# A change to a kernel

A Trainium2 kernel in raw Bass. Each change is traced through the code before it is run; then its result is given, and at the end why.

## The inputs

From the reference program:

~~~python
kernel_name = 'mk_prb_d1_jaxref_r8_00d929'
~~~

The reference program's inputs, by name, type and shape:

~~~text
L0_attn_x: float32 [32, 256, 128]
L0_attn_Wq: float32 [128, 128]
L0_attn_bq: float32 [128]
L0_attn_Wk: float32 [128, 128]
L0_attn_bk: float32 [128]
L0_attn_Wv: float32 [128, 128]
L0_attn_bv: float32 [128]
L0_attn_Wm: float32 [128, 128]
L0_attn_bm: float32 [128]
L0_ffn_w_ln1: float32 [128]
L0_ffn_Wq: float32 [128, 1024]
L0_ffn_Wkva: float32 [128, 48]
L0_ffn_Wkvb: float32 [16, 512]
L0_ffn_Wo: float32 [1024, 128]
L0_ffn_w_ln2: float32 [128]
L0_ffn_Wgate: float32 [128, 8]
L0_ffn_expert_bias: float32 [8]
L0_ffn_Wg: float32 [8, 128, 64]
L0_ffn_Wu: float32 [8, 128, 64]
L0_ffn_Wd: float32 [8, 64, 128]
L0_ffn_sWg: float32 [1, 128, 64]
L0_ffn_sWu: float32 [1, 128, 64]
L0_ffn_sWd: float32 [1, 64, 128]
~~~

## The kernel

This version passes the check below. Parts that the changes do not touch are left out, as marked.

~~~python
from contextlib import ExitStack
import numpy as np
import concourse.bass as bass
from concourse import mybir
F32 = mybir.dt.float32
F32R = mybir.dt.float32r
BF16 = mybir.dt.bfloat16
ALU = mybir.AluOpType
ACT = mybir.ActivationFunctionType
AX = mybir.AxisListType
H = 16
D = 128
S = 256
EPS = 1e-5
BIG = -1e30
WIDE = [(0, 0), (0, 2), (0, 4), (0, 6), (1, 4), (1, 6)]
UNITS = [(kt, qt, 8 * hh) for hh in range(2) for kt, qt in ((0, 0), (0, 1), (1, 1))]
class Seen:
    def __init__(self, e):
        self.e, self.had = e, {}
    def wait_ge(self, sem, value):
        if self.had.get(id(sem), 0) < value:
            self.had[id(sem)] = value
            self.e.wait_ge(sem, value)
def bc(ap, n):
    return ap.unsqueeze(1).broadcast_to([ap.shape[0], n, ap.shape[1]])
def bl(ap, n):
    return ap.unsqueeze(len(ap.shape)).broadcast_to([*ap.shape, n])
def build(nc, I, out, NB):
    with ExitStack() as ctx:
        def sb(name, shape, dt=F32):
            return ctx.enter_context(nc.sbuf_tensor(name, shape, dt))
        def sem(name):
            return ctx.enter_context(nc.semaphore(name))
        MX = ctx.enter_context(nc.psum_tensor("psm", [128, 2, 512], F32))
        EX = ctx.enter_context(nc.psum_tensor("pse", [128, 2, 512], F32))
        PV = ctx.enter_context(nc.psum_tensor("psv", [128, 512], F32))
        MISC = [ctx.enter_context(nc.psum_tensor(f"ps{i}", [128, 512], F32)) for i in range(3)]
        xs = sb("xs", [128, 12, 128])
        qsA = [sb(f"qsA{i}", [98, H, S], BF16) for i in range(2)]
        ksA = [sb(f"ksA{i}", [98, H, S], BF16) for i in range(2)]
        qsB = [sb(f"qsB{i}", [128, H, S], F32R) for i in range(2)]
        ks1 = [sb(f"ks1{i}", [98, S], F32R) for i in range(2)]
        ksm = sb("ksm", [128, 4, 128], F32R)
        same = sb("same", [32, S], F32R)
        ks2 = [sb(f"ks2{i}", [98, S], F32R) for i in range(2)]
        vA = [sb(f"vA{i}", [128, 2, H, 9]) for i in range(3)]
        vB = [sb(f"vB{i}", [128, 2, 17]) for i in range(3)]
        PTs = sb("PT", [128, 4, 2, 512])
        PT = [PTs[:, i] for i in range(4)]
        R0 = [sb(f"R0{i}", [128, H, 8]) for i in range(2)]
        R1 = [sb(f"R1{i}", [128, H, 4]) for i in range(2)]
        negm = [sb(f"negm{i}", [128, 32]) for i in range(2)]
        cA = sb("cA", [128, 2, 32], BF16)
        cB = sb("cB", [128, 2, 32], F32R)
        ident = sb("ident", [128, 128])
        identb = sb("identb", [128, 128], BF16)
        maskb = sb("maskb", [128, 128], BF16)
        cs4 = sb("cs4", [128, 3, S])
        kcs = sb("kcs", [96, 2, S])
        wqk = sb("wqk", [128, 2, 256], F32R)
        wvA = sb("wvA", [128, 2, 128], F32R)
        wmA = sb("wmA", [128, 128])
        cols = sb("cols", [128, 5])
        crow = sb("crow", [128, 128])
        wqx = sb("wqx", [128, 2, 768], F32R)
        wkk = sb("wkk", [128, 2, 192], F32R)
        wvo = sb("wvo", [128, 2, 128])
        gw = sb("gw", [128, 8])
        gb = sb("gb", [128, 8])
        pri = sb("pri", [128, 8])
        wgs = sb("wgs", [128, 2, 640], F32R)
        wus = sb("wus", [128, 2, 512], F32R)
        wds = sb("wds", [128, 5, 128])
        selr = sb("selr", [128, 4, 128], F32R)
        half = sb("half", [128, 16])
        xs2 = sb("xs2", [128, 2, 512], F32R)
        xn = [sb(f"xn{i}", [128, 2, 128]) for i in range(4)]
        h1 = sb("h1", [128, 2, 128])
        pA = sb("pA", [128, 3, 2, S], BF16)
        tc_ = sb("tc_", [128, 2, 2, S])
        ts_ = sb("ts_", [128, 2, 2, S])
        fA, rA = ts_[:, 0], ts_[:, 1]
        pB = sb("pB", [128, 2, 3, 2, S], F32R)
        kt_ = sb("kt_", [96, 2, S])
        OT = [sb(f"OT{i}", [128, 512]) for i in range(2)]
        rden = [sb(f"rden{i}", [128, 16]) for i in range(2)]
        AT = sb("AT", [128, 2, 128])
        BT = sb("BT", [128, 2, 256])
        aT = sb("aT", [128, 768])
        x2T = aT[:, 0:512]
        yy = sb("yy", [128, 4, 128])
        zz = [sb(f"zz{i}", [128, 4, 128]) for i in range(2)]
        x2 = sb("x2", [128, 512], F32R)
        x2lo = sb("x2lo", [128, 512], F32R)
        hT = sb("hT", [128, 5, 512])
        th = [sb(f"th{i}", [128, 512]) for i in range(2)]
        cbs = [sb(f"cbs{i}", [128, 512]) for i in range(2)]
        st = sb("st", [128, 8, 6])
        mv = sb("mv", [128, 8, 2])
        sm = sb("sm", [128, 8, 16])
        rt = sb("rt", [128, 12, 4, 8])
        rs = sb("rs", [128, 12, 4])
        ct2 = sb("ct2", [128, 512], F32R)
        chi = sb("chi", [128, 4, 8], F32R)
        sq, dT = th[0], th[1]
        scrA = [nc.dram_tensor(f"scrA{i}", (3, 2, 128, S), BF16).ap() for i in range(2)]
        scrB = [nc.dram_tensor(f"scrB{i}", (12, 128, S), F32).ap() for i in range(2)]
        d_x = [sem(f"d_x{i}") for i in range(3)]
        d_w = [sem(f"d_w{i}") for i in range(4)]
        d_aw, d_ar = ([sem(f"d_a{n}{i}") for i in range(2)] for n in "wr")
        d_a0 = sem("d_a0")
        d_bw = [sem(f"d_bw{i}") for i in range(2)]
        d_br = [[sem(f"d_br{i}{j}") for j in range(2)] for i in range(2)]
        d_mk = sem("d_mk")
        d_c = [sem(f"d_c{i}") for i in range(2)]
        d_o = [sem(f"d_o{i}") for i in range(2)]
        s_mx, s_mr, s_ex, s_pt, s_pv, s_ot = (sem(n) for n in ("s_mx", "s_mr", "s_ex", "s_pt", "s_pv", "s_ot"))
        s_sd = sem("s_sd")
        s_full, s_free = ([sem(f"s_{n}{i}") for i in range(3)] for n in ("full", "free"))
        s_rm, s_cc = sem("s_rm"), sem("s_cc")
        s_st1, s_pw1, s_st2, s_pw2, s_xn, s_xt = (sem(n) for n in ("s_st1", "s_pw1", "s_st2", "s_pw2", "s_xn", "s_xt"))
        s_pa0, s_ra, s_pa1, s_pa2 = (sem(n) for n in ("s_pa0", "s_ra", "s_pa1", "s_pa2"))
        s_pb0, s_tr, s_pb1, s_pb2, s_kt, s_ks, s_km, s_mk = (sem(n) for n in ("s_pb0", "s_tr", "s_pb1", "s_pb2", "s_kt", "s_ks", "s_km", "s_mk"))
        s_y, s_z, s_sq, s_ms, s_x2, s_xl = (sem(n) for n in ("s_y", "s_z", "s_sq", "s_ms", "s_x2", "s_xl"))
        s_dd, s_ee, s_cm, s_th, s_h = (sem(n) for n in ("s_dd", "s_ee", "s_cm", "s_th", "s_h"))
        s_half, s_zq, s_zk, s_k1, s_ksi, s_wa, s_wn, s_wb, s_sa, s_sb = (
            sem(n) for n in ("s_half", "s_zq", "s_zk", "s_k1", "s_ksi", "s_wa", "s_wn", "s_wb", "s_sa", "s_sb"))
        s_bv = sem("s_bv")
        s_v, s_g = sem("s_v"), sem("s_g")
        raw = hT[:, 0].rearrange("p (g c) -> p g c", g=4)
        raw2 = BT[:, 0].rearrange("p (g r) -> p g r", g=4)
        raw3 = PTs[:, 2, 0].rearrange("p (g c) -> p g c", g=4)
        selw = OT[1][0:16].rearrange("p (f m) -> p f m", f=4)
        stage = pB[:].rearrange("p u k a t -> p (u k a t)").bitcast(F32)
        sqk, sx, skk = stage[:, 0:256], stage[:, 256:768], stage[:, 768:960]
        w1, w2 = cols[:, 2:3], cols[:, 3:4]
        TH = (0, 1, 3, 4, 2)
        WQK, WIDB, WX, WKK, WN, WMASK, WV = range(1, 8)
        WGU, WSEL, WD, WGW = 3, 4, 5, 6
        use, turns, ends = {}, [0] * 3, [(-99, 0)] * 3
        def claim(w, now, hold, *task):
            i = ends.index(min(ends))
            assert ends[i][0] <= now, task
            ends[i] = now + hold, len(use)
            use[task] = i, turns[i]
            if turns[i]:
                w.wait_ge(s_free[i], turns[i])
            turns[i] += 1
            return MISC[i], s_full[i]
        def arrived(w, *task):
            i, n = use[task]
            w.wait_ge(s_full[i], n + 1)
            return MISC[i], s_free[i]
        def released(w, *task):
            i, n = use[task]
            w.wait_ge(s_free[i], n + 1)
        def unit(br, b, u):
            return 12 * b + 6 * br + u
        def seeds(g):
            return 2 * (g // 3) + g % 3 // 2
        block = ctx.enter_context(nc.Block())
        @block.tensor
        def _(e):
            w = Seen(e)
            now = 0
            def mm(o, l, r, start, stop):
                return e.matmul(o, l, r, start=start, stop=stop, skip_group_check=True)
            def mm3(o, l, r, start, stop):
                mm(o, l[0], r[0], start, False)
                mm(o, l[0], r[1], False, False)
                return mm(o, l[1], r[0], False, stop)
            def mask(bk, i, start):
                w.wait_ge(s_wa, WMASK)
                return mm(bk[:, i].rearrange("p (h q) -> p h q", h=4), identb[:], bc(maskb[:], 4), start, True)
            def scores(br, b, bk, u, i, K, start):
                s = b % 2
                kt, qt, h0 = UNITS[u]
                keys, queries = slice(128 * kt, 128 * kt + 128), slice(128 * qt, 128 * qt + 128)
                if br == 0:
                    for j in range(4):
                        h = h0 + 4 * i + j
                        t = mm(bk[:, i, 128 * j:128 * j + 128], ksA[s][0:K, h, keys], qsA[s][0:K, h, queries], start and j == 0, True)
                else:
                    o = bk[:, i].rearrange("p (h q) -> p h q", h=4)
                    r = qsB[s][0:K, h0 + 4 * i:h0 + 4 * i + 4, queries]
                    mm(o, ks1[s][0:K, keys], r, start, False)
                    t = mm(o, ks2[s][0:K, keys], r, False, True)
                return t
            def wide_scores(b, u, i):
                s, (kt, q0) = b % 2, WIDE[u]
                keys, queries = slice(128 * kt, 128 * kt + 128), slice(32 * (q0 + i), 32 * (q0 + i) + 32)
                o = MX[:, i].rearrange("p (h q) -> p h q", h=H)
                if kt == q0 // 4:
                    mm(o, ksm[:, (q0 + i) % 4], qsB[s][:, :, queries], True, False)
                else:
                    mm(o, ks1[s][0:96, keys], qsB[s][0:96, :, queries], True, False)
                return mm(o, ks2[s][0:96, keys], qsB[s][0:96, :, queries], False, True)
            def max_unit(br, b, u):
                g = unit(br, b, u)
                if g >= 1:
                    w.wait_ge(s_mr, g)
                if br == 0:
                    if b or u >= 3:
                        w.wait_ge(d_ar[b % 2], 192 * (b // 2 + 1))
                    else:
                        w.wait_ge(d_a0, 192)
                else:
                    for hh in range(2):
                        w.wait_ge(d_br[b % 2][hh], 112 * (b // 2 + 1))
                    w.wait_ge(d_mk, 64)
                    w.wait_ge(s_ks, b + 1)
                    if u not in (2, 3):
                        w.wait_ge(s_km, 2 * b + 1 + u // 4)
                if br == 1:
                    for i in range(2):
                        t = wide_scores(b, u, i)
                else:
                    for i in range(2):
                        t = scores(br, b, MX, u, i, 96, True)
                    if UNITS[u][0] == UNITS[u][1]:
                        for i in range(2):
                            t = mask(MX, i, False)
                t.then_inc(s_mx, 1)
            def exp_unit(br, b, u):
                g = unit(br, b, u)
                if g == 0:
                    for i in range(2):
                        mask(EX, i, True)
                else:
                    w.wait_ge(s_pt, g)
                w.wait_ge(d_c[br], 32 * (b + 1))
                diagonal = UNITS[u][0] == UNITS[u][1]
                for i in range(2):
                    if diagonal and g:
                        w.wait_ge(s_sd, 2 * seeds(g) - 1 + i)
                    t = scores(br, b, EX, u, i, 98, not diagonal)
                t.then_inc(s_ex, 1)
            def pv_half(br, b, hh):
                n = 4 * b + 2 * br + hh
                w.wait_ge(s_pt, 3 * n + 3)
                released(w, ("v", "k2")[br], b)
                w.wait_ge(s_sa, 1)
                if n:
                    w.wait_ge(s_ot, n)
                for u in range(3 * hh, 3 * hh + 3):
                    kt, qt, h0 = UNITS[u]
                    for i in range(8):
                        a, j = divmod(i, 4)
                        v = vA[b % 3][:, kt, h0 + i, :] if br == 0 else vB[b % 3][:, kt, :]
                        c = 256 * a + 128 * qt
                        t = mm(PV[32 * j:32 * j + (9, 17)[br], c:c + 128], v,
                               PT[unit(br, b, u) % 4][:, a, 128 * j:128 * j + 128], u == 3 * hh and a == 0, True)
                t.then_inc(s_pv, 1)
            def join_max(br, b):
                bk, f = claim(w, now, 0, "join", br, b)
                w.wait_ge(s_rm, 2 * b + br + 1)
                e.transpose(bk[:, 0:128], R0[br][:].rearrange("p h q -> p (h q)"), ident[:]).then_inc(f, 1)
            def norm(br, b, hh):
                n = 4 * b + 2 * br + hh
                bk, f = claim(w, now, 0, "norm", br, b, hh)
                w.wait_ge(s_ot, n + 1)
                for qt in range(2):
# ... lines 264 to 277 left out
            def prep_qk(b):
                bk, f = claim(w, now, 0, "qk", b)
                released(w, "x", b)
                w.wait_ge(s_wa, WQK)
                mm3(bk[:, 0:256], [wqk[:, u, 0:128] for u in range(2)], xnT, True, True)
                mm3(bk[:, 256:512], [wqk[:, u, 128:256] for u in range(2)], xnT, False, True).then_inc(f, 1)
            def prep_nope(b):
                bk, f = claim(w, now, 0.5, "np", b)
                w.wait_ge(s_wa, WN)
                mm3(bk[:, 0:256], [wqx[:, u, 0:128] for u in range(2)], h1T, True, True)
                mm3(bk[:, 256:512], [wqx[:, u, 128:256] for u in range(2)], h1T, False, True).then_inc(f, 1)
            def prep_v(b):
                bk, f = claim(w, now, 0, "v", b)
                w.wait_ge(s_wa, WV)
                wv = wvA[:].rearrange("p u c -> p (u c)")
                for i in range(2):
                    for x in range(2):
                        t = mm(bk[:, 256 * i:256 * i + 256], xnT[x][:, 128 * i:128 * i + 128], wv, i == 0 and x == 0, x == 1)
                t.then_inc(f, 1)
            def prep_rope(b, a):
                bk, f = claim(w, now, 0, "rope", a, b)
                w.wait_ge(s_wa, WX)
                mm3(bk[:, 0:256], [wqx[:, u, 256 + 128 * a:384 + 128 * a] for u in range(2)], h1T, True, True)
                mm3(bk[:, 256:512], [wqx[:, u, 512 + 128 * a:640 + 128 * a] for u in range(2)], h1T, False, True).then_inc(f, 1)
            def prep_kk(b):
                bk, f = claim(w, now, 0, "kk", b)
                w.wait_ge(s_wa, WKK)
                mm3(bk[0:96, 0:256], [wkk[:, u, 0:96] for u in range(2)], h1T, True, True)
                mm3(bk[0:96, 256:512], [wkk[:, u, 96:192] for u in range(2)], h1T, False, True).then_inc(f, 1)
            def prep_k2(b):
                bk, f = claim(w, now, 0, "k2", b)
                w.wait_ge(s_kt, b + 1)
                for i in range(2):
                    t = e.transpose(bk[:, 16 * i:16 * i + 16], kt_[0:16, 0, 128 * i:128 * i + 128], ident[0:16, 0:16])
                t.then_inc(f, 1)
# ... lines 313 to 335 left out
            def moe_x(p):
                bk, f = claim(w, now, 0, "mx", p)
                w.wait_ge(s_x2, p + 1)
                for i in range(4):
                    t = e.transpose(bk[:, 128 * i:128 * i + 128], th[0][:, 128 * i:128 * i + 128], ident[:])
                t.then_inc(f, 1)
            def moe_gate(p):
                bk, f = claim(w, now, 0.5, "gate", p)
                released(w, "mx", p)
                w.wait_ge(s_wb, WGW)
                for i in range(4):
                    t = mm(bk[:, 8 * i:8 * i + 8], x2T[:, 128 * i:128 * i + 128], gw[:], i == 0, True)
                t.then_inc(f, 1)
            def moe_c(p):
                bk, f = claim(w, now, 0, "ct", p)
                w.wait_ge(s_cm, p + 1)
                cc = rt[:, 9:11].rearrange("p a i x -> p (a i x)").rearrange("p (i x) -> p i x", i=4)
                for i in range(4):
                    t = e.transpose(bk[0:16, 128 * i:128 * i + 128], cc[:, i, :], ident[:])
                t.then_inc(f, 1)
            def moe_sel(p, f):
                bk, s = claim(w, now, 0, "sel", f, p)
                released(w, "ct", p)
                w.wait_ge(s_wb, WSEL)
                mm(bk[:], selr[:, f, :], ct2[:], True, True).then_inc(s, 1)
            def moe_g(p, f):
                bk, s = claim(w, now, 0, "g", f, p)
                w.wait_ge(s_wb, WGU)
                w.wait_ge(s_xl, p + 1)
                mm3(bk[:], [wgs[:, u, 128 * f:128 * f + 128] for u in range(2)], xx, True, True).then_inc(s, 1)
            def moe_u(p, f):
                bk, s = claim(w, now, 0, "u", f, p)
                mm3(bk[:], [wus[:, u, 128 * f:128 * f + 128] for u in range(2)], xx, True, True).then_inc(s, 1)
            def moe_d(p, fs):
# ... lines 370 to 373 left out
                for f in fs:
                    M = 128 if f < 4 else 64
# ... lines 376 to 383 left out
            def moe_t(p):
                bk, f = claim(w, now, 0, "mt", p)
                released(w, "wd", p)
                for i in range(4):
                    t = e.transpose(bk[:, 128 * i:128 * i + 128], dT[:, 128 * i:128 * i + 128], ident[:])
                t.then_inc(f, 1)
            def setup_wn():
                bk, f = claim(w, now, 0, "wn")
                w.wait_ge(d_w[1], 96)
                for g in range(4):
                    t = mm(bk[:, 64 * g:64 * g + 64], raw[:, g, :], raw2[:, g, :], g == 0, g == 3)
                t.then_inc(f, 1)
            def setup_wvo():
                bk, f = claim(w, now, 1, "wv")
                w.wait_ge(d_w[2], 48)
                w.wait_ge(d_w[3], 192)
                for g in range(4):
                    t = mm(bk[:, 64 * g:64 * g + 64], raw3[:, g, :], raw2[:, g, :], g == 0, g == 3)
                t.then_inc(f, 1)
            def setup_wvt():
                bk, f = claim(w, now, 1, "wvt")
                released(w, "wv")
                for a in range(2):
                    t = e.transpose(bk[:, 128 * a:128 * a + 128], aT[:, 128 * a:128 * a + 128], ident[:])
                t.then_inc(f, 1)
            def setup_row():
                bk, f = claim(w, now, 1, "row")
                w.wait_ge(s_bv, 1)
                mm(bk[:, 0:128], sq[:, 0:128], wmA[:], True, True).then_inc(f, 1)
# ... lines 413 to 423 left out
            for c in range(-1, NB + 3):
# ... lines 425 to 427 left out
                before, body, soon, soon3 = 1 <= c <= NB, 0 <= c < NB, c + 2 < NB, c + 3 < NB
                moe, done = 0 <= p < NB // 2, 1 <= p <= NB // 2
                for k in range(12):
                    now = 12 * c + k
# ... lines 432 to 482 left out
                    if k == 0:
                        if body:
                            join_max(1, c)
                        if even and done:
                            moe_d(p - 1, (1,))
                    if k == 1 and even and done:
                        moe_d(p - 1, (2, 3))
                    if k == 2:
                        if soon:
                            prep_qk(n2)
                        if even and done:
                            moe_t(p - 1)
                    if k == 3 and n1 < NB:
# ... lines 496 to 526 left out
                            moe_u(p, 1)
                        if odd and moe:
                            moe_d(p, (4, 0))
        @block.vector
        def _(e):
            w = Seen(e)
            own = [0]
            def step(i):
                own[0] += 1
                i.then_inc(s_v, 1)
            def after():
                w.wait_ge(s_v, own[0])
            def stats(b):
                c, o = slice(2 * (b % 6), 2 * (b % 6) + 2), 2 * (b % 4)
                w.wait_ge(d_x[b // 2 % 3], 16 * (b // 6 + 1))
                for i in range(2):
                    step(e.bn_stats(st[:, o + i, :], xs[:, 2 * (b % 6) + i, :]))
                    after()
                    step(e.bn_aggr(mv[:, o + i, :], st[:, o + i, :]))
                after()
                step(e.tensor_copy(sm[:, 6, c], mv[:, o:o + 2, 0]))
                e.tensor_scalar(sm[:, 0, c], mv[:, o:o + 2, 1], EPS, None, ALU.add).then_inc(s_st1, 1)
            def stats2(b):
                c, o = slice(2 * (b % 6), 2 * (b % 6) + 2), 2 * (b % 4)
                w.wait_ge(s_pw1, b + 1)
                step(e.tensor_tensor(sm[:, 2, c], sm[:, 1, c], sm[:, 1, c], ALU.mult))
                after()
                step(e.tensor_tensor(sm[:, 3, c], sm[:, 2, c], mv[:, o:o + 2, 1], ALU.mult))
                after()
                e.tensor_scalar(sm[:, 7, c], sm[:, 3, c], EPS, None, ALU.add).then_inc(s_st2, 1)
            def prep_n(b):
                c = slice(2 * (b % 6), 2 * (b % 6) + 2)
                w.wait_ge(s_pw2, 1)
                step(e.tensor_tensor(sm[:, 5, c], sm[:, 1, c], sm[:, 4, c], ALU.mult))
                after()
                for i in range(2):
                    j = 2 * (b % 6) + i
                    e.tensor_scalar(xn[b % 4][:, i, :], xs[:, j, :], sm[:, 6, j:j + 1], sm[:, 1, j:j + 1], ALU.subtract, ALU.mult)
                    t = e.tensor_scalar(h1[:, i, :], xs[:, j, :], sm[:, 6, j:j + 1], sm[:, 5, j:j + 1], ALU.subtract, ALU.mult)
                t.then_inc(s_xn, 1)
            def prep_xlo(b):
                bk, f = arrived(w, "x", b)
                w.wait_ge(s_xt, b + 1)
                e.tensor_tensor(xs2[:, 1], bk[:], xs2[:, 0].bitcast(F32), ALU.subtract).then_inc(f, 1)
            def prep_a0(b):
                released(w, "qk", b)
                if b >= 1:
                    w.wait_ge(d_aw[(b - 1) % 2], 16 * ((b - 1) // 2 + 1))
                e.tensor_copy(pA[:, 0], fA[:]).then_inc(s_pa0, 1)
            def prep_a1(b):
                w.wait_ge(s_ra, b + 1)
                e.tensor_copy(pA[:, 1], rA[:]).then_inc(s_pa1, 1)
            def prep_blo(b):
                bk, f = arrived(w, "np", b)
                w.wait_ge(s_pb0, b + 1)
                e.tensor_tensor(pB[:, 1, 0], bk[:].rearrange("p (a t) -> p a t", a=2), pB[:, 0, 0].bitcast(F32), ALU.subtract).then_inc(f, 1)
            def prep_rope(b, a):
                bk, f = arrived(w, "rope", a, b)
                bk3 = bk[:].rearrange("p (a t) -> p a t", a=2)
                w.wait_ge(d_w[2], 48)
                w.wait_ge(s_pa2, b + 1)
                if b >= 1:
                    w.wait_ge(s_pb2, b)
                e.tensor_tensor(tc_[:, a], bk3, bc(cs4[:, 0], 2), ALU.mult)
                e.tensor_tensor(ts_[:, a, 1], bk3[:, 0, :], cs4[:, 1, :], ALU.mult)
                e.tensor_tensor(ts_[:, a, 0], bk3[:, 1, :], cs4[:, 2, :], ALU.mult).then_inc(f, 1)
            def prep_v(b):
                bk, f = arrived(w, "v", b)
                if b >= 3:
                    w.wait_ge(s_pv, 4 * (b - 2))
                v = bk[:].rearrange("p (i u h d) -> p i h d u", i=2, u=2, h=H)
                e.tensor_reduce(vA[b % 3][:, :, :, 0:8], v, AX.X, ALU.add).then_inc(f, 1)
            def prep_k2(b):
                bk, f = arrived(w, "k2", b)
                if b >= 3:
                    w.wait_ge(s_pv, 4 * (b - 2))
                e.tensor_copy(vB[b % 3][:, :, 0:16], bk[:, 0:32].rearrange("p (a r) -> p a r", a=2)).then_inc(f, 1)
            def prep_kk(b):
                bk, f = arrived(w, "kk", b)
                w.wait_ge(d_w[2], 48)
                if b >= 1:
                    arrived(w, "k2", b - 1)
                    w.wait_ge(s_ks, b)
                e.tensor_tensor(kt_[:, 0:2], bk[0:96, :].rearrange("p (a t) -> p a t", a=2), kcs[:], ALU.mult).then_inc(f, 1)
                released(w, "kk", b)
                e.tensor_tensor(kt_[:, 0], kt_[:, 0], kt_[:, 1], ALU.add).then_inc(s_kt, 1)
            def prep_ks(b):
                s = b % 2
                w.wait_ge(s_kt, b + 1)
                if b >= 2:
                    w.wait_ge(s_ex, unit(1, b - 2, 5) + 1)
                w.wait_ge(s_ksi, s + 1)
                step(e.tensor_copy(ks1[s][0:96, :], kt_[:, 0]))
                after()
                e.tensor_tensor(ks2[s][0:96, :], kt_[:, 0], ks1[s][0:96, :].bitcast(F32), ALU.subtract).then_inc(s_ks, 1)
# ... lines 622 to 633 left out
            def join_max(br, b):
                w.wait_ge(s_mr, unit(br, b, 5) + 1)
                e.tensor_tensor(R0[br][:, :, 4:8], R0[br][:, :, 4:8], R1[br][:], ALU.max).then_inc(s_rm, 1)
            def max_row(br, b):
# ... lines 638 to 646 left out
                e.tensor_tensor(cc[:, 1], negm[br][:], hi, ALU.subtract).then_inc(s_cc, 1)
            def norm(br, b, hh):
                o = (4 * b + 2 * br + hh) % 2
                d = (8, 16)[br]
                bk, f = arrived(w, "norm", br, b, hh)
                v = bk[:].rearrange("p (q h r) -> p q h r", q=2, h=8)
                rd = rden[o][:].rearrange("p (q h) -> p q h", q=2)
# ... lines 654 to 657 left out
                arrived(w, "wv")
                dst = (AT, BT)[br][:].rearrange("p q (h r) -> p q h r", r=d)[:, :, 8 * hh:8 * hh + 8, :]
                e.tensor_tensor(dst, v[:, :, :, 0:d], bl(rd, d), ALU.mult).then_inc(f, 1)
            def tail(b):
                p, o = b // 2, 2 * (b % 2)
# ... lines 663 to 670 left out
            def moe_ms(p):
                w.wait_ge(s_sq, 2 * p + 2)
                e.tensor_scalar(rs[:, 1], rs[:, 0], 1.0 / 128, EPS, ALU.mult, ALU.add).then_inc(s_ms, 1)
            def moe_split(p):
                released(w, "mx", p)
                step(e.tensor_copy(x2[:], x2T))
                after()
                e.tensor_tensor(x2lo[:], x2T, x2[:].bitcast(F32), ALU.subtract).then_inc(s_xl, 1)
# ... lines 679 to 693 left out
            def moe_route2(p):
                after()
                step(e.scalar_tensor_tensor(D2, O1, BIG, DD, ALU.mult, ALU.add))
# ... lines 697 to 709 left out
            def moe_route4(p):
                w.wait_ge(s_ee, p + 1)
                after()
                step(e.tensor_tensor(WW, O2, EE, ALU.mult))
                after()
                step(e.tensor_reduce(rs[:, 7], WW, AX.X, ALU.add))
                after()
                step(e.reciprocal(rs[:, 8], rs[:, 7]))
            def moe_route5(p):
                CC = rt[:, 9:11].rearrange("p a i x -> p (a i x)").rearrange("p (i x) -> p i x", i=4)
# ... lines 720 to 726 left out
            def moe_hg(p, f):
                M = 128 if f < 4 else 64
# ... lines 729 to 738 left out
            def moe_hu(p, f):
                a = th[f % 2][:]
                released(w, "g", f, p)
                bu, fu = arrived(w, "u", f, p)
                e.tensor_tensor(a, a, bu[:], ALU.mult).then_inc(fu, 1)
            def moe_out(p):
                bk, f = arrived(w, "mt", p)
                w.wait_ge(s_z, 2 * p + 2)
                e.tensor_tensor(zz[p % 2][:], bk[:].rearrange("p (i c) -> p i c", i=4), zz[p % 2][:], ALU.add).then_inc(f, 1)
            def split(hi, lo, src):
                step(e.tensor_copy(hi, src))
                after()
                return e.tensor_tensor(lo, src, hi.bitcast(F32), ALU.subtract)
            def setup_qk():
                w.wait_ge(d_w[0], 64)
                split(wqk[:, 0], wqk[:, 1], sqk).then_inc(s_wa, 1)
                e.tensor_copy(identb[:], ident[:]).then_inc(s_wa, 1)
            def setup_stack(i):
                e.memset(ksA[i][:], 0.0).then_inc(s_zk, 1)
                e.memset(ks1[i][96:98, :].bitcast(F32), 1.0)
                e.memset(ks2[i][96:98, :].bitcast(F32), 0.0).then_inc(s_ksi, 1)
# ... lines 760 to 775 left out
            def setup_masks():
                w.wait_ge(d_mk, 32)
                e.tensor_copy(ksm[96:128], zz[0][96:128])
                e.tensor_copy(same[:], zz[1][0:32, 0:2, :].rearrange("p i c -> p (i c)")).then_inc(s_mk, 1)
            def setup_values():
                for i in range(3):
                    e.memset(vA[i][:, :, :, 8:9], 1.0)
                    e.memset(vB[i][:, :, 16:17], 1.0)
                e.memset(PV[:], 0.0).then_inc(s_sa, 1)
            def setup_experts(i):
                w.wait_ge(d_w[3], 192)
                m, f, c = ((wgs[:, :, 512:640], 1, 128), (wgs[:, :, 0:512], 0, 512), (wus, 2, 512))[i]
                v = PT[f // 2][:, f % 2, 0:c]
                step(e.tensor_scalar(v, v, w2, None, ALU.mult))
                after()
                split(m[:, 0], m[:, 1], v).then_inc(s_wb, 1)
# ... lines 792 to 799 left out
            def setup_wvo():
                bk, f = arrived(w, "wv")
                e.tensor_copy(aT[:, 0:256], bk[:, 0:256]).then_inc(f, 1)
            def setup_wvt():
                bk, f = arrived(w, "wvt")
                e.tensor_copy(wvo[:], bk[:, 0:256].rearrange("p (a c) -> p a c", a=2)).then_inc(f, 1)
                e.tensor_copy(sq[:, 0:128], cols[:, 4:5].broadcast_to([128, 128])).then_inc(s_bv, 1)
            def setup_row():
                bk, f = arrived(w, "row")
                e.tensor_tensor(crow[:], bk[:, 0:128], crow[:], ALU.add).then_inc(f, 1)
# ... lines 810 to 827 left out
            for c in range(-1, NB + 3):
                n1, n2, p = c + 1, c + 2, c // 2 - 1
                even, odd = c % 2 == 0, c % 2 == 1
                before, body, soon, soon3 = 1 <= c <= NB, 0 <= c < NB, c + 2 < NB, c + 3 < NB
                moe, done = 0 <= p < NB // 2, 1 <= p <= NB // 2
                for k in range(12):
                    br, u = divmod(k, 6)
                    if k == 0 and odd and moe:
                        moe_hu(p, 1)
                    if k == 1 and body:
                        max_row(1, c)
                    if k == 3 and even and done:
                        moe_out(p - 1)
                    if k == 4:
# ... lines 842 to 905 left out
                            join_max(0, n1)
                        if soon:
                            prep_rope(n2, 0)
                    if k == 6:
                        if even and moe:
                            moe_ms(p)
                        if n1 < NB:
                            max_row(0, n1)
                        if soon3:
                            stats2(n2 + 1)
                    if k == 8:
                        if even and moe:
                            moe_split(p)
                        if odd and moe:
                            moe_hg(p, 2)
                    if k == 9 and even and moe:
                        moe_hg(p, 0)
                        moe_route1(p)
                    if k == 10:
                        if odd and moe:
                            moe_hg(p, 3)
                        if even and moe:
                            moe_route2(p)
                    if k == 11:
                        if n1 < NB:
                            join_max(1, n1)
                        if even and moe:
                            moe_hg(p, 1)
                            moe_route3(p)
        @block.scalar
        def _(e):
            w = Seen(e)
            def prep_x(b):
                bk, f = arrived(w, "x", b)
                if b >= 1:
                    arrived(w, "rope", 1, b - 1)
                    arrived(w, "v", b - 1)
                e.activation(xs2[:, 0], bk[:], ACT.Copy).then_inc(s_xt, 1)
            def prep_qk(b):
                bk, f = arrived(w, "qk", b)
                if b >= 1:
                    w.wait_ge(s_tr, 2 * b)
                e.activation(fA[:, 0, :], bk[:, 0:256], ACT.Identity, bias=cols[:, 0:1])
                e.activation(fA[:, 1, :], bk[:, 256:512], ACT.Identity, bias=cols[:, 1:2]).then_inc(f, 1)
            def prep_nope(b):
                bk, f = arrived(w, "np", b)
                if b >= 1:
                    w.wait_ge(d_bw[(b - 1) % 2], 16 * ((b - 1) // 2 + 1))
                e.activation(pB[:, 0, 0], bk[:].rearrange("p (a t) -> p a t", a=2), ACT.Copy).then_inc(s_pb0, 1)
            def prep_rot(b):
                w.wait_ge(s_tr, 2 * b + 2)
                e.activation(pB[:, 0, 1:3], tc_[:].rearrange("p a x t -> p x a t"), ACT.Copy).then_inc(s_pb1, 1)
            def exp_unit(br, b, u, row):
                g = unit(br, b, u)
                w.wait_ge(s_ex, g + 1)
                if g >= 4:
                    w.wait_ge(s_pv, (g - 4) // 3 + 1)
                else:
                    w.wait_ge(s_wb, WGU)
                    arrived(w, "wv")
                e.activation(PT[g % 4], EX[:], ACT.Exp, scale=(8.0 ** -0.5, 0.125)[br]).then_inc(s_pt, 1)
                if row:
                    max_row(*row)
                if g % 3 and g + 1 < 12 * NB:
                    w.wait_ge(s_pt, g + 1)
                    for i in range(2):
                        e.activation(EX[:, i].rearrange("p (h q) -> p h q", h=4), bc(maskb[:], 4), ACT.Copy).then_inc(s_sd, 1)
            def evict(br, b, hh):
                n = 4 * b + 2 * br + hh
                w.wait_ge(s_pv, n + 1)
                if n >= 2:
                    m = n - 2
                    arrived(w, "norm", m // 2 % 2, m // 4, m % 2)
                else:
                    w.wait_ge(s_wb, WSEL)
                e.activation(OT[n % 2][:], PV[:], ACT.Copy).then_inc(s_ot, 1)
            def tail(b):
                bk, f = arrived(w, "ta", b)
                released(w, "wvt")
                if b >= 1:
                    arrived(w, "to", b - 1)
                if b >= 2:
                    arrived(w, "gate", (b - 2) // 2)
                    w.wait_ge(s_xl, (b - 2) // 2 + 1)
                e.activation(aT[:, 0:256], bk[:, 0:256], ACT.Copy).then_inc(f, 1)
                bk, f = arrived(w, "tb", b)
                e.activation(aT[:, 256:768], bk[:], ACT.Copy).then_inc(f, 1)
            def max_row(br, b):
                s = b % 2
                w.wait_ge(s_cc, 2 * b + br + 1)
                if b >= 2:
                    w.wait_ge(s_ex, unit(br, b - 2, 5) + 1)
                w.wait_ge(s_zq, s + 1)
                for r in range(2):
                    dst, src = (qsA, qsB)[br][s][96 + r:97 + r, :, :], (cA, cB)[br][:, r]
                    if br:
                        dst, src = dst.bitcast(F32), src.bitcast(F32)
                    e.dma_start(dst.rearrange("o h (b c) -> o (h b) c", c=32), src).then_inc(d_c[br], 16)
            def moe_sq(p, a):
                w.wait_ge(s_y, 2 * p + 2)
                if p >= 1:
                    released(w, "mt", p - 1)
                released(w, "row")
                for i in range(2 * a, 2 * a + 2):
                    t = e.activation(sq[:, 128 * i:128 * i + 128], yy[:, i, :], ACT.Square, accum_out=rs[:, 0, i:i + 1])
                t.then_inc(s_sq, 1)
            def moe_x(p):
                bk, f = arrived(w, "mx", p)
                e.activation(x2T, bk[:], ACT.Copy).then_inc(f, 1)
            def moe_exp(p):
                w.wait_ge(s_dd, p + 1)
                e.activation(rt[:, 2], rt[:, 1], ACT.Exp).then_inc(s_ee, 1)
            def moe_c(p):
                bk, f = arrived(w, "ct", p)
                e.activation(ct2[0:16, :], bk[0:16, :], ACT.Copy).then_inc(f, 1)
            def moe_sel(p, f):
                bk, s = arrived(w, "sel", f, p)
                n = 4 * p + f
                if n >= 2:
                    w.wait_ge(s_h, n - 1)
                e.activation(cbs[f % 2][:], bk[:], ACT.Copy).then_inc(s, 1)
            def moe_th(p, f):
                M = 128 if f < 4 else 64
# ... lines 1029 to 1036 left out
            def moe_d(p):
                bk, f = arrived(w, "wd", p)
                e.activation(dT[:], bk[:], ACT.Copy).then_inc(f, 1)
            def setup_stack(i):
                w.wait_ge(s_zk, i + 1)
                e.activation(ksA[i][96:98, :, :], ksA[i][96:98, :, :], ACT.Copy, bias=1.0).then_inc(s_k1, 1)
            setup_stack(0)
            prep_x(0)
# ... lines 1045 to 1047 left out
            for c in range(-1, NB + 3):
                n1, n2, p = c + 1, c + 2, c // 2 - 1
                even, odd = c % 2 == 0, c % 2 == 1
                before, body, soon, soon3 = 1 <= c <= NB, 0 <= c < NB, c + 2 < NB, c + 3 < NB
                moe, done = 0 <= p < NB // 2, 1 <= p <= NB // 2
                for k in range(12):
                    br, u = divmod(k, 6)
# ... lines 1055 to 1059 left out
                    if k == 2:
                        if even and done:
                            moe_d(p - 1)
                        if before:
# ... lines 1064 to 1107 left out
        def _(e):
            w = Seen(e)
            own = [0]
            def step(i):
                own[0] += 1
                i.then_inc(s_g, 1)
                w.wait_ge(s_g, own[0])
            def stats(b):
                c = slice(2 * (b % 6), 2 * (b % 6) + 2)
                w.wait_ge(s_half, 1)
                w.wait_ge(s_st1, b + 1)
                e.tensor_tensor(sm[:, 1, c], sm[:, 0, c], half[:, 0:2], ALU.pow).then_inc(s_pw1, 1)
# ... lines 1120 to 1139 left out
            def prep_r0(b):
                w.wait_ge(s_pa0, b + 1)
                if b >= 1:
                    w.wait_ge(s_pa2, b)
                e.tensor_tensor(rA[:], fA[:], pA[:, 0], ALU.subtract).then_inc(s_ra, 1)
            def prep_r1(b):
                w.wait_ge(s_pa1, b + 1)
                e.tensor_tensor(pA[:, 2], rA[:], pA[:, 1], ALU.subtract).then_inc(s_pa2, 1)
            def prep_rope(b, a):
                released(w, "rope", a, b)
                e.tensor_tensor(tc_[:, a], tc_[:, a], ts_[:, a], ALU.add).then_inc(s_tr, 1)
            def prep_rlo(b):
                rot = tc_[:].rearrange("p a x t -> p x a t")
                w.wait_ge(s_pb1, b + 1)
                e.tensor_tensor(pB[:, 1, 1:3], rot, pB[:, 0, 1:3].bitcast(F32), ALU.subtract).then_inc(s_pb2, 1)
            def prep_km(b, kt):
                w.wait_ge(s_ks, b + 1)
                if kt or b:
                    w.wait_ge(s_mx, unit(1, b, 1) + 1 if kt else unit(1, b - 1, 5) + 1)
                e.tensor_copy(ksm[0:96], bc(ks1[b % 2][0:96, 128 * kt:128 * kt + 128], 4)).then_inc(s_km, 1)
# ... lines 1160 to 1167 left out
            def moe_x(p):
                w.wait_ge(s_ms, p + 1)
                step(e.tensor_tensor(rs[:, 2], rs[:, 1], half[:, 0:4], ALU.pow))
                e.tensor_tensor(th[0][:].rearrange("p (i c) -> p i c", i=4), yy[:], bl(rs[:, 2], 128), ALU.mult).then_inc(s_x2, 1)
            def moe_h(p, f):
                released(w, "u", f, p)
                released(w, "sel", f, p)
                e.tensor_tensor(hT[:, f, :], th[f % 2][:], cbs[f % 2][:], ALU.mult).then_inc(s_h, 1)
# ... lines 1176 to 1179 left out
            stats2(1)
            e.memset(qsA[0][:], 0.0).then_inc(s_zq, 1)
            prep_r0(0)
            prep_r1(0)
# ... lines 1184 to 1186 left out
            prep_rlo(0)
            e.memset(qsA[1][:], 0.0).then_inc(s_zq, 1)
            for c in range(-1, NB + 3):
                n1, n2, p = c + 1, c + 2, c // 2 - 1
                even, odd = c % 2 == 0, c % 2 == 1
                before, soon, soon3 = 1 <= c <= NB, c + 2 < NB, c + 3 < NB
                moe, done = 0 <= p < NB // 2, 1 <= p <= NB // 2
                for k in range(12):
                    if k == 3 and soon:
                        prep_r0(n2)
                    if k in (4, 8) and n1 < NB:
                        prep_km(n1, k // 8)
                    if k == 4:
                        if before:
                            tail(c - 1)
                        if soon:
                            prep_r1(n2)
                        if soon3:
                            stats(n2 + 1)
                    if k == 5 and soon:
                        prep_rope(n2, 0)
                    if k == 6 and odd and moe:
                        moe_h(p, 0)
                    if k == 7:
                        if even and moe:
                            moe_x(p)
                        if soon3:
                            stats2(n2 + 1)
                        if soon:
                            prep_rope(n2, 1)
                    if k == 8 and odd and moe:
                        moe_h(p, 1)
                    if k == 9:
                        if odd and moe:
                            moe_h(p, 2)
                        if soon:
                            prep_rlo(n2)
                    if k == 10 and soon3:
                        prep_n(n2 + 1)
                    if k == 11 and odd and moe:
                        moe_h(p, 3)
        @block.sync
        def _(e):
            w = Seen(e)
            def load_x(c):
                j = c % 3
                if c >= 3:
                    w.wait_ge(s_z, 2 * c - 4)
                e.dma_start(xs[:, 4 * j:4 * j + 4, :], I["x"][512 * c:512 * c + 512, :].rearrange("(n p) c -> p n c", p=128)).then_inc(d_x[j], 16)
            def stack_a(b):
                s = b % 2
                w.wait_ge(s_pa2, b + 1)
                if b >= 2:
                    w.wait_ge(d_ar[s], 192 * (b // 2))
                e.dma_start(scrA[s].rearrange("x q p t -> p (x q) t"), pA[:].rearrange("p x q t -> p (x q) t")).then_inc(d_aw[s], 16)
                w.wait_ge(d_aw[s], 16 * (b // 2 + 1))
                if b >= 2:
                    w.wait_ge(s_ex, unit(0, b - 2, 5) + 1)
                w.wait_ge(s_zq, s + 1)
                w.wait_ge(s_k1, s + 1)
                for h, n, done in ((0, 16, d_ar[s]),) if b else ((0, 8, d_a0), (8, 8, d_ar[0])):
                    for q, dst, order in ((0, qsA[s], (0, 0, 0, 1, 1, 2)), (1, ksA[s], (0, 1, 2, 0, 1, 0))):
                        for r, part in enumerate(order):
                            e.dma_start(dst[8 * r:8 * r + 8, h:h + n, :],
                                        scrA[s][part, q].rearrange("(d h) t -> d h t", d=8)[:, h:h + n, :]).then_inc(done, 16)
            def stack_b(b):
                s = b % 2
                w.wait_ge(s_pb2, b + 1)
                if b >= 2:
                    for hh in range(2):
                        w.wait_ge(d_br[s][hh], 112 * (b // 2))
                e.dma_start(scrB[s].rearrange("x p t -> p x t"), pB[:].bitcast(F32).rearrange("p u k a t -> p (u k a) t")).then_inc(d_bw[s], 16)
            def read_b(b, hh):
                s = b % 2
                w.wait_ge(d_bw[s], 16 * (b // 2 + 1))
                if b >= 2:
                    w.wait_ge(s_ex, unit(1, b - 2, 3 * hh + 2) + 1)
                e.dma_start(qsB[s][96:98, 8 * hh:8 * hh + 8, :].bitcast(F32), bc(same[0:2].bitcast(F32), 8)).then_inc(d_br[s][hh], 16)
                for x in range(2):
                    for kd in range(3):
                        r0 = 48 * x + 16 * kd
                        src = scrB[s][6 * x + 2 * kd + hh].rearrange("(r h) t -> r h t", r=16)
                        e.dma_start(qsB[s][r0:r0 + 16, 8 * hh:8 * hh + 8, :].bitcast(F32), src).then_inc(d_br[s][hh], 16)
            def store(p):
                released(w, "mt", p)
                e.dma_start(out[512 * p:512 * p + 512, :].rearrange("(n p) c -> p n c", p=128), zz[p % 2][:]).then_inc(d_o[p % 2], 16)
            load_x(0)
            for i, pairs in enumerate((
                    ((ident[:], I["ident"]), (cols[:], I["cols"]), (sqk[:, 0:128], I["Wq"]), (sqk[:, 128:256], I["Wk"])),
                    ((raw2, I["WkvbT"]), (raw, I["WnT"]), (sx, I["Wx"]), (skk, I["Wkk"]), (th[0][:, 0:128], I["mask"]),
                     (th[1][:, 0:128], I["Wv"])),
                    ((cs4[:], I["cs"]), (kcs[:], I["kcs"]), (selw, I["sel"])),
                    ((raw3, I["WoN"]), (wmA[:], I["Wm"]), (crow[:], I["bm"].broadcast_to([128, 128])), (gw[:], I["Wgate"]),
                     (gb[:], I["eb"].broadcast_to([128, 8])), (pri[:], I["pri"].broadcast_to([128, 8])),
                     (PT[0][:, 0].rearrange("p (e i) -> p e i", e=8), I["Wg"].rearrange("e c i -> c e i")), (PT[0][:, 1, 0:64], I["sWg"][0]),
                     (PT[1][:, 0].rearrange("p (e i) -> p e i", e=8), I["Wu"].rearrange("e c i -> c e i")), (PT[0][:, 1, 64:128], I["sWu"][0]),
                     (wds[:, 0:4, :], I["Wd"].rearrange("(t e) i c -> (e i) t c", e=2)), (wds[0:64, 4, :], I["sWd"][0])))):
                if i == 3:
                    load_x(1)
                if i == 3:
                    e.dma_start(zz[0][96:128], I["above"]).then_inc(d_mk, 16)
                    e.dma_start(zz[1][0:32, 0:2, :].rearrange("p i c -> p (i c)"), I["same"]).then_inc(d_mk, 16)
                for dst, src in pairs:
                    e.dma_start(dst, src).then_inc(d_w[i], 16)
            stack_a(0)
            w.wait_ge(s_mk, 1)
            for s in range(2):
                e.dma_start(qsB[s][98:128].bitcast(F32), bc(same[2:32].bitcast(F32), H)).then_inc(d_mk, 16)
            stack_b(0)
            read_b(0, 0)
            read_b(0, 1)
            for c in range(-1, NB + 3):
                n2, p = c + 2, c // 2 - 1
                even, soon, done = c % 2 == 0, c + 2 < NB, 1 <= p <= NB // 2
                for k in range(12):
                    if k == 3 and even and done:
                        store(p - 1)
                    if k == 5 and soon:
                        stack_a(n2)
                    if k == 6 and even and c // 2 + 2 < NB // 2:
                        load_x(c // 2 + 2)
                    if k == 11 and soon:
                        stack_b(n2)
                        read_b(n2, 0)
                        read_b(n2, 1)
            w.wait_ge(d_o[0], 16 * (NB // 4))
            w.wait_ge(d_o[1], 16 * (NB // 4))
def layout(inputs):
    f = {k: np.asarray(v) for k, v in inputs.items()}
    A, B = "L0_attn_", "L0_ffn_"
# ... lines 1317 to 1355 left out
def kernel(**inputs):
# ... lines 1357 to 1360 left out
    for name, v in layout(inputs).items():
        arrays[f"in_{name}"] = v
        aps[name] = nc.dram_tensor(f"in_{name}", v.shape, mybir.dt.from_np(v.dtype), kind="ExternalInput").ap()
    n = arrays["in_x"].shape[0]
    o = nc.dram_tensor("out_0", (n, 128), F32, kind="ExternalOutput").ap()
# ... lines 1366 to 1369 left out
~~~

## The check

Each version is built for the chip and then run in the instruction-level simulator with its race detector on. The run must end, and the outputs must be finite and agree with the reference within bounds. A version can fail by a data race, a semaphore race, a deadlock, NaN or inf, wrong values, a read of memory that it has not written, or a refusal by the build. The simulator fills memory that was never written with NaN and refuses most reads of bytes that still belong to an earlier tile. The race detector takes semaphore waits and drains, with what follows from them, as order. Queue order serves between TensorE's matmuls and transposes, except in the row-tile case below; on another engine it does not order a compute instruction's write after an earlier compute instruction's read, whatever the distance. It also counts as data races, when nothing orders them, two engines on one PSUM bank and 32-partition quadrant, reads included; two matmuls from different row tiles of one tiling mode into one bank and quadrant; and two Pool instructions in which different Q7 cores both read or both write the same 16 partitions, the cores being counted from each operand's start partition. A wait on an engine's compute instruction covers its earlier compute instructions. Most reads of SBUF or PSUM bytes last written under another tensor's name are refused, padding included.

## Change 1, to the kernel above

~~~diff
--- before.py
+++ after.py
@@ -15,6 +15,7 @@
 BIG = -1e30
 WIDE = [(0, 0), (0, 2), (0, 4), (0, 6), (1, 4), (1, 6)]
 UNITS = [(kt, qt, 8 * hh) for hh in range(2) for kt, qt in ((0, 0), (0, 1), (1, 1))]
+RUNS = (((0, 0, 2), (2, 0, 1), (3, 0, 1), (4, 1, 2)), ((0, 0, 2), (2, 1, 2), (4, 0, 1), (5, 0, 1)))
 class Seen:
     def __init__(self, e):
         self.e, self.had = e, {}
@@ -104,13 +105,13 @@
         ct2 = sb("ct2", [128, 512], F32R)
         chi = sb("chi", [128, 4, 8], F32R)
         sq, dT = th[0], th[1]
-        scrA = [nc.dram_tensor(f"scrA{i}", (3, 2, 128, S), BF16).ap() for i in range(2)]
-        scrB = [nc.dram_tensor(f"scrB{i}", (12, 128, S), F32).ap() for i in range(2)]
+        scrA = [nc.dram_tensor(f"scrA{i}", (2, 24, H, S), BF16).ap() for i in range(2)]
+        scrB = [nc.dram_tensor(f"scrB{i}", (2, 96, 8, S), F32).ap() for i in range(2)]
         d_x = [sem(f"d_x{i}") for i in range(3)]
         d_w = [sem(f"d_w{i}") for i in range(4)]
         d_aw, d_ar = ([sem(f"d_a{n}{i}") for i in range(2)] for n in "wr")
         d_a0 = sem("d_a0")
-        d_bw = [sem(f"d_bw{i}") for i in range(2)]
+        d_bw = [[sem(f"d_bw{i}{j}") for j in range(2)] for i in range(2)]
         d_br = [[sem(f"d_br{i}{j}") for j in range(2)] for i in range(2)]
         d_mk = sem("d_mk")
         d_c = [sem(f"d_c{i}") for i in range(2)]
@@ -202,12 +203,12 @@
                     w.wait_ge(s_mr, g)
                 if br == 0:
                     if b or u >= 3:
-                        w.wait_ge(d_ar[b % 2], 192 * (b // 2 + 1))
+                        w.wait_ge(d_ar[b % 2], 128 * (b // 2 + 1))
                     else:
-                        w.wait_ge(d_a0, 192)
+                        w.wait_ge(d_a0, 128)
                 else:
                     for hh in range(2):
-                        w.wait_ge(d_br[b % 2][hh], 112 * (b // 2 + 1))
+                        w.wait_ge(d_br[b % 2][hh], 32 * (b // 2 + 1))
                     w.wait_ge(d_mk, 64)
                     w.wait_ge(s_ks, b + 1)
                     if u not in (2, 3):
@@ -571,7 +572,7 @@
             def prep_a0(b):
                 released(w, "qk", b)
                 if b >= 1:
-                    w.wait_ge(d_aw[(b - 1) % 2], 16 * ((b - 1) // 2 + 1))
+                    w.wait_ge(d_aw[(b - 1) % 2], 32 * ((b - 1) // 2 + 1))
                 e.tensor_copy(pA[:, 0], fA[:]).then_inc(s_pa0, 1)
             def prep_a1(b):
                 w.wait_ge(s_ra, b + 1)
@@ -950,7 +951,8 @@
             def prep_nope(b):
                 bk, f = arrived(w, "np", b)
                 if b >= 1:
-                    w.wait_ge(d_bw[(b - 1) % 2], 16 * ((b - 1) // 2 + 1))
+                    for a in range(2):
+                        w.wait_ge(d_bw[(b - 1) % 2][a], 16 * ((b - 1) // 2 + 1))
                 e.activation(pB[:, 0, 0], bk[:].rearrange("p (a t) -> p a t", a=2), ACT.Copy).then_inc(s_pb0, 1)
             def prep_rot(b):
                 w.wait_ge(s_tr, 2 * b + 2)
@@ -1237,36 +1239,33 @@
                 s = b % 2
                 w.wait_ge(s_pa2, b + 1)
                 if b >= 2:
-                    w.wait_ge(d_ar[s], 192 * (b // 2))
-                e.dma_start(scrA[s].rearrange("x q p t -> p (x q) t"), pA[:].rearrange("p x q t -> p (x q) t")).then_inc(d_aw[s], 16)
-                w.wait_ge(d_aw[s], 16 * (b // 2 + 1))
+                    w.wait_ge(d_ar[s], 128 * (b // 2))
+                for q in range(2):
+                    e.dma_start(scrA[s][q].rearrange("(x d) h t -> (d h) x t", x=3), pA[:, :, q]).then_inc(d_aw[s], 16)
+                w.wait_ge(d_aw[s], 32 * (b // 2 + 1))
                 if b >= 2:
                     w.wait_ge(s_ex, unit(0, b - 2, 5) + 1)
                 w.wait_ge(s_zq, s + 1)
                 w.wait_ge(s_k1, s + 1)
                 for h, n, done in ((0, 16, d_ar[s]),) if b else ((0, 8, d_a0), (8, 8, d_ar[0])):
-                    for q, dst, order in ((0, qsA[s], (0, 0, 0, 1, 1, 2)), (1, ksA[s], (0, 1, 2, 0, 1, 0))):
-                        for r, part in enumerate(order):
-                            e.dma_start(dst[8 * r:8 * r + 8, h:h + n, :],
-                                        scrA[s][part, q].rearrange("(d h) t -> d h t", d=8)[:, h:h + n, :]).then_inc(done, 16)
+                    for q, dst in ((0, qsA[s]), (1, ksA[s])):
+                        for r, x, m in RUNS[q]:
+                            e.dma_start(dst[8 * r:8 * (r + m), h:h + n, :], scrA[s][q, 8 * x:8 * (x + m), h:h + n, :]).then_inc(done, 16)
             def stack_b(b):
                 s = b % 2
                 w.wait_ge(s_pb2, b + 1)
                 if b >= 2:
                     for hh in range(2):
-                        w.wait_ge(d_br[s][hh], 112 * (b // 2))
-                e.dma_start(scrB[s].rearrange("x p t -> p x t"), pB[:].bitcast(F32).rearrange("p u k a t -> p (u k a) t")).then_inc(d_bw[s], 16)
+                        w.wait_ge(d_br[s][hh], 32 * (b // 2))
+                for a in range(2):
+                    e.dma_start(scrB[s][a].rearrange("(x r) h t -> (r h) x t", x=6), pB[:, :, :, a].bitcast(F32).rearrange("p u k t -> p (u k) t")).then_inc(d_bw[s][a], 16)
             def read_b(b, hh):
                 s = b % 2
-                w.wait_ge(d_bw[s], 16 * (b // 2 + 1))
+                w.wait_ge(d_bw[s][hh], 16 * (b // 2 + 1))
                 if b >= 2:
                     w.wait_ge(s_ex, unit(1, b - 2, 3 * hh + 2) + 1)
                 e.dma_start(qsB[s][96:98, 8 * hh:8 * hh + 8, :].bitcast(F32), bc(same[0:2].bitcast(F32), 8)).then_inc(d_br[s][hh], 16)
-                for x in range(2):
-                    for kd in range(3):
-                        r0 = 48 * x + 16 * kd
-                        src = scrB[s][6 * x + 2 * kd + hh].rearrange("(r h) t -> r h t", r=16)
-                        e.dma_start(qsB[s][r0:r0 + 16, 8 * hh:8 * hh + 8, :].bitcast(F32), src).then_inc(d_br[s][hh], 16)
+                e.dma_start(qsB[s][0:96, 8 * hh:8 * hh + 8, :].bitcast(F32), scrB[s][hh]).then_inc(d_br[s][hh], 16)
             def store(p):
                 released(w, "mt", p)
                 e.dma_start(out[512 * p:512 * p + 512, :].rearrange("(n p) c -> p n c", p=128), zz[p % 2][:]).then_inc(d_o[p % 2], 16)
~~~

### Trace

1. The hunks in order.
- `RUNS` is new: a table of (row group, source part, length), one list for q and one for k.
- `scrA` changes from (3, 2, 128, S) to (2, 24, H, S). `scrB` changes from (12, 128, S) to (2, 96, 8, S). `d_bw` changes from 2 semaphores to a 2 by 2 grid.
- `max_unit`: thresholds on `d_ar` and `d_a0` go from 192 to 128, and `d_br` from 112 to 32.
- Vector `prep_a0`: `d_aw` step goes from 16 to 32.
- Scalar `prep_nope`: waits on both `d_bw[..][a]`.
- `stack_a`: two writes per batch, and reads driven by `RUNS`. `stack_b`: two writes, one per `a`. `read_b`: one 96-row read instead of six 16-row reads.

2. Does the scrA write place bytes where the reads expect them? `scrA[s][q]` is (24, 16, 256). `"(x d) h t -> (d h) x t"` with x=3 gives d=8 at stride 4096, h=16 at stride 256 and x at stride 32768. Merging d with h needs 16 * 256 = 4096, which is exactly d's stride. The target is [128, 3, 256]. The source `pA[:, :, q]` drops the third axis of [128, 3, 2, 256] and leaves [128, 3, 256], with partitions in dim 0. Both are BF16, so no cast occurs on the SP queue. Partition p = 16d + h is also how the old `"(d h) t -> d h t", d=8` read it. Shape and meaning agree.

3. The row order differs from the old one. Does the dot product survive? q runs: (0,0,2) puts parts 0,1 in groups 0,1; (2,0,1) puts 0; (3,0,1) puts 0; (4,1,2) puts 1,2. So q = 0,1,0,0,1,2. k runs: (0,0,2) gives 0,1; (2,1,2) gives 1,2; (4,0,1) and (5,0,1) give 0,0. So k = 0,1,1,2,0,0. The pairs are (0,0), (1,1), (0,1), (0,2), (1,0), (2,0). The old lists pair as (0,0), (0,1), (0,2), (1,0), (1,1), (2,0). The six products are the same in another order. Only fp32 summation order moves.

4. Bounds and coverage of the A reads. The last q run writes rows 32:48 from source rows 8:24, and the k run (2,1,2) writes 16:32 from 8:24. Every row in 0:48 is written once on both sides, as before. Rows 48:96 still come from the memsets, guarded by `s_zq` and `s_zk`/`s_k1`. Source and destination are both [8m, n, 256]. All 24 source rows are covered by the two writes and `w.wait_ge(d_aw[s], 32 * (b // 2 + 1))`. No NaN byte can enter here.

5. The A counts. Each of two operands issues four DMAs: 8 * 16 = 128 per head range. For b=0, heads 0:8 raise `d_a0` to 128 and heads 8:16 raise `d_ar[0]` to 128. For b=1, `d_ar[1]` reaches 128. For b=2, `d_ar[0]` reaches 256, and `max_unit` waits 128 * 2. At the last batch NB-1, the total is 128 * (b // 2 + 1), the same as the wait. Eight DMAs share one semaphore, and the Trainium skill's DMA page warns that shared counts fill early. Here each threshold is the whole of what has been issued. The next round is issued only after `w.wait_ge(d_ar[s], 128 * (b // 2))`, so no other increment can stand in.

6. Two writes now share `d_aw[s]`; can a reader pass on one? Batch 0 totals 32, batch 2 totals 64. `stack_a` and `prep_a0` both ask for 32 per turn: `prep_a0(1)` waits `d_aw[0]` at 32, `prep_a0(3)` at 64. Batch b+2's writes start after the queue has waited for batch b's 32. The overwrite of `pA` parts 1 and 2 follows through `s_pa0`, `s_ra` and `s_pa1`.

7. Is scrA[0] free when batch 2 writes it, given that heads 0:8 of batch 0 report on `d_a0` and not on `d_ar[0]`? `stack_a(2)` waits `s_pa2` at 3. That descends from `prep_r1(2)`, then `prep_a0(2)` with `released(w, "qk", b)`, then Scalar's `prep_qk(2)`, then the TensorE instruction in c=0, k=2. The printed part does not show where unit (0,0,0) of batch 0 is issued. Its wait on `d_a0` moved to 128, the full count of eight DMAs, so whatever order followed from it at 192 follows now.

8. The scrB layout. `scrB[s][a]` is (96, 8, 256); `"(x r) h t -> (r h) x t"`, x=6, gives r=16 at stride 2048 and h=8 at 256, which merge since 8 * 256 = 2048. The source `pB[:, :, :, a]` is [128, 2, 3, 256], with u at 1536 and k at 512; 3 * 512 = 1536, so (u k) is a uniform step of 512 and the result is [128, 6, 256]. The bitcast is 4 bytes to 4 bytes. Row 16(3u + k) + r equals the old `r0 = 48 * x + 16 * kd` plus r, and `a` equals the old `hh` in `6 * x + 2 * kd + hh`. The data land in the same rows of `qsB`.

9. The single read: destination `qsB[s][0:96, 8*hh:8*hh+8, :]` is [96, 8, 256], the source the same. Partitions are in dim 0 only. Runs are at least 1 KiB, so descriptors are far below 65,535 per engine. With the `same` row copy that is two DMAs, 32 per half and batch. `max_unit` and `stack_b` use 32. For b=2 the total is 64, asked as 32 * 2.

10. Is the split `d_bw` safe? `read_b(b, 0)` waits only `d_bw[s][0]`, and reads only `scrB[s][0]`, which the a=0 DMA wrote in full. `read_b(b, 1)` waits the other. `stack_b(2)` writes both halves after `d_br[0][0]` and `d_br[0][1]` at 32, so both readers of batch 0 are done. The `pB` reuse: `prep_nope(1)` loops `for a in range(2)` at 16, so both DMAs that read `pB` have finished before `pB[:, 0, 0]` is rewritten. Vector's `prep_blo` follows through `s_pb0`, Scalar's `prep_rot` is later on the same queue, after that wait, and Pool's `prep_rlo` follows `s_pb1`.

11. Overwriting `qsB` rows 0:96: the `s_ex` wait at unit(1, b-2, 3hh+2) stays in front of both DMAs. The old six reads stood behind that same wait and touched the same bytes, so the ordered set is unchanged. Rows 96:98 and 98:128 are disjoint from the new read.

12. Deadlock: the sync queue's added requirement is a second `d_aw` and `d_bw` DMA, both issued before any wait on them. No cycle arises. Two more semaphores leave the total under the 256 on the core, of which some are reserved.

13. Left-out lines in `max_unit`'s callers, `tail`, `prep_x` and others might mention `d_bw` or `d_br`; nothing printed shows so, and they are not judged.

14. Weighing: no fault found. The riskiest access is the 96-row read of `scrB[s][hh]` behind its own half's semaphore, closed by `w.wait_ge(d_bw[s][hh], 16 * (b // 2 + 1))`, together with the two-way wait in `prep_nope`. The forecast is that the version passes.

Verdict before the run: it passes the check (chance of passing: 90 in 100).

### Result

The version passed the check. It also gave the right result on a Trainium2 chip.

## Why change 1 passed

A near version failed with a semaphore race:

~~~text
SemaphoreRace: Activation (I-18776) waits for semaphore $112 d_bw0 >= 16, which can be met by SP (I-23171) (incremented it to 16) and also by SP (I-23172) (incremented it to 32): on hardware the wait may pass after either.
~~~

From that version to this one:

~~~diff
--- before.py
+++ after.py
@@ -112,5 +112,5 @@
         d_aw, d_ar = ([sem(f"d_a{n}{i}") for i in range(2)] for n in "wr")
         d_a0 = sem("d_a0")
-        d_bw = [sem(f"d_bw{i}") for i in range(2)]
+        d_bw = [[sem(f"d_bw{i}{j}") for j in range(2)] for i in range(2)]
         d_br = [[sem(f"d_br{i}{j}") for j in range(2)] for i in range(2)]
         d_mk = sem("d_mk")
@@ -573,5 +573,5 @@
                 released(w, "qk", b)
                 if b >= 1:
-                    w.wait_ge(d_aw[(b - 1) % 2], 16 * ((b - 1) // 2 + 1))
+                    w.wait_ge(d_aw[(b - 1) % 2], 32 * ((b - 1) // 2 + 1))
                 e.tensor_copy(pA[:, 0], fA[:]).then_inc(s_pa0, 1)
             def prep_a1(b):
@@ -952,5 +952,6 @@
                 bk, f = arrived(w, "np", b)
                 if b >= 1:
-                    w.wait_ge(d_bw[(b - 1) % 2], 16 * ((b - 1) // 2 + 1))
+                    for a in range(2):
+                        w.wait_ge(d_bw[(b - 1) % 2][a], 16 * ((b - 1) // 2 + 1))
                 e.activation(pB[:, 0, 0], bk[:].rearrange("p (a t) -> p a t", a=2), ACT.Copy).then_inc(s_pb0, 1)
             def prep_rot(b):
@@ -1258,8 +1259,8 @@
                         w.wait_ge(d_br[s][hh], 32 * (b // 2))
                 for a in range(2):
-                    e.dma_start(scrB[s][a].rearrange("(x r) h t -> (r h) x t", x=6), pB[:, :, :, a].bitcast(F32).rearrange("p u k t -> p (u k) t")).then_inc(d_bw[s], 16)
+                    e.dma_start(scrB[s][a].rearrange("(x r) h t -> (r h) x t", x=6), pB[:, :, :, a].bitcast(F32).rearrange("p u k t -> p (u k) t")).then_inc(d_bw[s][a], 16)
             def read_b(b, hh):
                 s = b % 2
-                w.wait_ge(d_bw[s], 32 * (b // 2 + 1))
+                w.wait_ge(d_bw[s][hh], 16 * (b // 2 + 1))
                 if b >= 2:
                     w.wait_ge(s_ex, unit(1, b - 2, 3 * hh + 2) + 1)
~~~

The easiest thing to break is the count of the write semaphores, since each single scratch write became two. In the near version both writes of a batch incremented `d_bw[s]` by 16, while Scalar's `prep_nope` still waited for 16 and `read_b` waited for 32. The message names this: Activation waits for `d_bw0` >= 16, which SP I-23171 (to 16) or SP I-23172 (to 32) can meet. The wait could pass with one DMA still reading `pB`, which the next activation overwrites.

Here each half has its own semaphore, raised once per batch. `w.wait_ge(d_bw[(b - 1) % 2][a], 16 * ((b - 1) // 2 + 1))`, looped over both `a`, therefore waits for both writes. `read_b` waits on `d_bw[s][hh]` for the half it reads.

The near version also left `prep_a0` at 16. Here it waits for the full 32.

The deciding rule is behind the message: an increment that a wait does not count, where it could stand in for one that it counts, must be ordered after that wait or after the increments that it counts. The DMA skill page agrees: DMAs in flight that share a semaphore can fill its count early. The layouts hold too: row 16(3u + k) + r of `scrB[s][a]` equals the old `r0` row, and `RUNS` keeps the six q/k products.

The trace in hindsight. The forecast was right. Step 10 decided it: both halves of `d_bw` are waited for at 16 before `pB` is rewritten. Step 6 did the same for `d_aw` at 32 and 64, and steps 3 and 8 for the layout.

Recounted: eight A reads give 128, two B reads give 32, and two scratch writes give 32 on `d_aw`.

Step 7 rested partly on left-out lines, since the caller that issues unit (0,0,0) is not printed. It argued from the order already present at 192. The clean race detector run settles that doubt for the simulator, and step 13's about unseen uses of `d_bw` and `d_br`. The chip run confirms the result there, though one right run does not prove every order.

To carry over. When one DMA is split into several that are in flight together and increment a semaphore, check every wait on it, on other engines too: let each ask for the full total of the batch, or give each part its own semaphore and let the code that reuses the source buffer wait on all of them or follow through such waits.
